# A change to a kernel

A Trainium2 kernel in raw Bass. Each change is traced through the code before it is run; then its result is given, and at the end why.

## The inputs

From the reference program:

~~~python
kernel_name = 'mk_xattn_seq_d2_seqx_r2_eb1a96'
~~~

The reference program's inputs, by name, type and shape:

~~~text
x: float32 [4, 1024, 1024]
ctx_2048: float32 [4, 64, 1024]
mask_Bx1xSxS2_ff0: float32 [4, 1, 1024, 64]
mask_BxS2_bf1: bool [4, 64]
L0_xattn_Wq: float32 [1024, 1024]
L0_xattn_bq: float32 [1024]
L0_xattn_Wk: float32 [1024, 256]
L0_xattn_bk: float32 [256]
L0_xattn_Wv: float32 [1024, 256]
L0_xattn_bv: float32 [256]
L0_xattn_Wo: float32 [1024, 1024]
L0_xattn_bo: float32 [1024]
L0_xattn_gamma: float32 [1024]
L0_xattn_beta: float32 [1024]
L1_xattn_Wq: float32 [1024, 1024]
L1_xattn_Wk: float32 [1024, 1024]
L1_xattn_Wv: float32 [1024, 1024]
L1_xattn_Wo: float32 [1024, 1024]
L1_xattn_ln_gamma: float32 [1024]
L1_xattn_ln_beta: float32 [1024]
L1_xattn_gate: float32 [1]
~~~

## The kernel

This version passes the check below. Parts that the changes do not touch are left out, as marked.

~~~python
from contextlib import ExitStack
import concourse.bass as bass
from concourse import mybir
F32 = mybir.dt.float32
F32R = mybir.dt.float32r
U8 = mybir.dt.uint8
ALU = mybir.AluOpType
ACT = mybir.ActivationFunctionType
AX_X = mybir.AxisListType.X
P = 128
BATCH, SEQ, D = 4, 1024, 1024
KEYS = 64
TOKENS = BATCH * SEQ
KT = D // P
BLK = 512
NBLK = TOKENS // BLK
TPB = BLK // P
NTILE = TOKENS // P
HALF = 512
H0, KVH0 = 32, 8
HD0 = D // H0
GRP = H0 // KVH0
# ... lines 23 to 28 left out
CTX = BATCH * KEYS
def f32(ap):
    return ap.bitcast(F32)
def three(nc, out, a, b, start, stop):
    nc.tensor.matmul(out, a[1], b[0], start=start, stop=False)
    nc.tensor.matmul(out, a[0], b[1], start=False, stop=False)
    return nc.tensor.matmul(out, a[0], b[0], start=False, stop=stop)
def row(ap, n):
    return ap.rearrange("(o n) -> o n", o=1).to_broadcast([P, n])
BASE = 17 * 1024
UNITS = NBLK * KT
SLOTS = 2 * NTILE
CHUNK = 256
NCHUNK = TOKENS // CHUNK
TAB, LEAD = 6, 4
def stored_in(u):
    v = u - 4 if u < UNITS + 2 else u - 5
    return [v] if 0 <= v < UNITS and u != UNITS + 2 else []
def after(eng, sem, n):
    if n > 0:
        eng.wait_ge(sem, n)
def program(nc, ps, ident, d, w):
    with ExitStack() as mem:
        def at(name, kb, shape, dt=F32):
            return nc.alloc_sbuf_tensor_at(name, shape, dt, offset=BASE + int(kb * 1024))
        def sem(name):
            return mem.enter_context(nc.semaphore("a_" + name))
        def sems(name, n):
            return [sem(f"{name}{i}") for i in range(n)]
# ... lines 58 to 64 left out
        wkr, wvr = at("wk0r", 168, [P, KT, KV0]), at("wv0r", 152, [P, KT, KV0])
        wk = [at("wk0h", 176, [P, KT, KV0], F32R), at("wk0l", 168, [P, KT, KV0], F32R)]
        wv = [at("wv0h", 184, [P, KT, KV0], F32R), at("wv0l", 152, [P, KT, KV0], F32R)]
        kst = [at(f"kst{h}", 136 + 2 * h, [P, BATCH, 2, KEYS], F32R) for h in range(2)]
        vst = [at(f"vst{r}", 140 + 2 * r, [P, KVH0, 2, HD0], F32R) for r in range(2)]
        kf, vf = at("kf", 202, [P, 2, CTX]), at("vf", 204, [P, 2, KV0])
        qs = [[at(f"qs{i}{x}", 152 + 4 * i + 2 * j, [P, TPB, P], F32R) for j, x in enumerate("hl")] for i in range(2)]
        kb = [at(f"kb{i}", 160 + 2 * i, [P, GRP, 2, KEYS], F32R) for i in range(2)]
        vb = [at(f"vb{i}", 164 + 2 * i, [P, 2, 2, P], F32R) for i in range(2)]
        pr = [at(f"pr{i}", 168 + 4 * i, [P, GRP, TPB, KEYS]) for i in range(2)]
        pTr = [at(f"pT{i}r", 176 + 8 * i, [P, 2, GRP, P]) for i in range(2)]
        pT = [[at(f"pT{i}h", 180 + 8 * i, [P, 2, GRP, P], F32R), at(f"pT{i}l", 176 + 8 * i, [P, 2, GRP, P], F32R)]
              for i in range(2)]
        ot = [at(f"ot{i}", 202 + 2 * i, [P, BLK]) for i in range(2)]
        mask = [at(f"mask{i}", 192 + i, [P, TPB, KEYS]) for i in range(2)]
        wor = at("wo0r", 64, [P, KT, D])
        wo = [at("wo0h", 0, [P, KT, D], F32R), at("wo0l", 64, [P, KT, D], F32R)]
        oc = [at(f"ocr{i}", o + 8, [P, KT, CHUNK]) for i, o in enumerate((128, 96))]
        oT = [[at(f"oc{i}h", o, [P, KT, CHUNK], F32R), at(f"oc{i}l", o + 8, [P, KT, CHUNK], F32R)]
              for i, o in enumerate((128, 96))]
# ... lines 85 to 99 left out
        def pieces(name, places):
            hi = [at(f"{name}{c}h", o, [P, 2, HALF], F32R) for c, o in enumerate(places)]
            lo = [at(f"{name}{c}l", o + 4, [P, 2, HALF], F32R) for c, o in enumerate(places)]
            return [hi, lo]
        A0 = (56, 112, 120, 152, 196, 160, 168, 180)
        A, B = pieces("A", A0), pieces("B", (0, 8, 16, 24, 64, 48, 40, 32))
# ... lines 106 to 116 left out
        def part(start, n):
            return small[:, start:start + n]
        bq, bk, bv_row, brow = part(0, KT), part(8, 2), at("bv", 128, [P, KV0]), at("brow", 129, [KT + 2, P])
# ... lines 120 to 124 left out
        rstd, nbias = part(118, 1), part(119, 1)
        gam1, bet1 = part(120, KT), part(128, KT)
        mx1, sm1, rs1, gate, gt = part(144, H1), part(160, H1), part(176, H1), part(192, 1), part(193, 1)
        Q = [ps[:, HALF * i:HALF * (i + 1)] for i in range(2)]
        S, TR = [ps[:, 1024:2048], ps[:, 2048:3072]], ps[:, 2048:3072]
        V = [ps[:, 3072 + HALF * i:][:, :HALF] for i in range(2)]
        C2 = ps[:, 0:2048]
        O, TT = Q, S[0]
        PJ = [TR[:, HALF * i:][:, :CTX] for i in range(2)]
        X = [V] + [[t[:, HALF * i:HALF * (i + 1)] for i in range(2)] for t in (TT, TR)]
        S1, O1 = [ps[:, 1024:2048], ps[:, 2048:3072]], V
        (ctx_ld, kv_ld0, kv_ld1, b_ld, bv_ld, b_turned, b_done, ones, ctx_t, ctx_hi, ctx_lo, kv_hi, kv_lo, k_done, v_done, kfull, k_hi, k_lo,
         vfull, v_hi, v_lo, kv_st, vv_st, wq_hi, wq_lo, x_turned, x_hi, x_lo, q_done, q_hi, q_lo, zeroed, mask_ld, scores,
         s_read, maxed, centered, exped, summed, recips, probs, p_turned, p_hi, p_lo, pv, o_ev) = (sem(n) for n in (
             "ctx_ld kv_ld0 kv_ld1 b_ld bv_ld b_turned b_done ones ctx_t ctx_hi ctx_lo kv_hi kv_lo k_done v_done kfull k_hi k_lo vfull v_hi "
             "v_lo kv_st vv_st wq_hi wq_lo x_turned x_hi x_lo q_done q_hi q_lo zeroed mask_ld scores s_read maxed centered "
             "exped summed recips probs p_turned p_hi p_lo pv o_ev").split())
        w_ld, x_ld, k_ld, v_ld, o_st = sems("w_ld", 4), sems("x_ld", 4), sems("k_ld", 2), sems("v_ld", 2), sems("o_st", 2)
        (wo_hi, wo_lo, c_ld, oc_hi, oc_lo, o_done, xbo, y_done, st_done, aggr, coef, applied, scaled, normed,
         wt_turned, wT_hi, wT_lo, w1_hi, w1_lo, wo1_turned, wo1_hi, wo1_lo, proj, bd_hi, bd_lo, outer, evac_a,
         evac_d) = (sem(n) for n in (
             "wo_hi wo_lo c_ld oc_hi oc_lo o_done xbo y_done st_done aggr coef applied scaled normed "
             "wt_turned wT_hi wT_lo w1_hi w1_lo wo1_turned wo1_hi wo1_lo proj bd_hi bd_lo outer evac_a evac_d").split())
# ... lines 148 to 166 left out
        def wq_early(u):
            return (2, 3) if u == 0 else ()
        def wq_late(u):
            return (4, 5) if u == 0 else (6,) if u == 3 else (7,) if u == 5 else ()
        def half(i):
            return slice(KT // 2 * i, KT // 2 * (i + 1))
        def next_x(u):
            t, g = divmod(u, KT)
            return 4 * (t + 1) + g // 2 if g % 2 == 0 and t + 1 < NBLK else None
        def wo_groups(u):
            return (u - (UNITS - 7),) if UNITS - 7 <= u < UNITS else ()
        def chunk0(u):
            i, r = divmod(u - 2 * KT - 14, 4)
            return i if 0 <= i < 4 and r == 0 else None
        def pairs(s):
            return range(3 * (s - 3), min(3 * (s - 2), 8))
        def place(f, r, i):
            pair, tile = 8 * f + r, 2 * ((8 * f + r) % 3) + i
            return ost_st[tile], 16 * (pair // 3)
        def table(h):
            return divmod(h - LEAD, TAB) if 0 <= h - LEAD < TAB * KT else (None, None)
        def load_x(eng, n):
            for a in range(4):
                eng.dma_start(xr[n % 4][32 * a:32 * (a + 1)], d["x"][P * n:P * (n + 1), 256 * a:256 * (a + 1)]
                              .rearrange("(t j) c -> j t c", t=TPB)).then_inc(x_ld[n % 4], 16)
        def sync(sp):
            def load_wq(c):
                sp.dma_start(wqr[:, :, 256 * c:256 * (c + 1)], w["Wq0"][:, 256 * c:256 * (c + 1)]
                             .rearrange("(p k) n -> p k n", k=KT)).then_inc(w_ld[c], 16)
            def load_wo(c):
                sp.dma_start(wor[:, :, 256 * c:256 * (c + 1)], w["Wo0"][:, 256 * c:256 * (c + 1)]
                             .rearrange("(k p) n -> p k n", p=P)).then_inc(w_ld[c], 16)
            def load_ctx(dst, done, rows=d["ctx"]):
                for b in range(BATCH):
                    sp.dma_start(dst[32 * b:32 * (b + 1)], rows[KEYS * b:KEYS * (b + 1), :]
                                 .rearrange("(r p) d -> p r d", r=2)).then_inc(done, 16)
            def store_norm():
                sp.wait_ge(n_applied, 2)
                for b in range(BATCH):
                    sp.dma_start(d["norm"][KEYS * b:KEYS * (b + 1), :].rearrange("(r p) d -> p r d", r=2),
                                 ctxe[32 * b:32 * (b + 1)]).then_inc(n_st, 16)
            def load_mask(t):
                sp.dma_start(mask[t % 2][:], d["mask"][BLK * t:BLK * (t + 1), :].rearrange("(p m) s -> p m s", m=TPB))\
                    .then_inc(mask_ld, 16)
# ... lines 211 to 234 left out
            def load_k(u):
                t, g = divmod(u, KT)
                for j in range(GRP):
                    sp.dma_start(f32(kb[u % 2][32 * j:32 * (j + 1), j]).rearrange("p x s -> p (x s)"),
                                 d["kv"][g // 4, t // 2, :, g % 4, :P]).then_inc(k_ld[u % 2], 16)
            def load_v(u):
                t, g = divmod(u, KT)
                for a in range(4):
                    sp.dma_start(f32(vb[u % 2][32 * a:32 * (a + 1), :, :, 32 * a:32 * (a + 1)]).rearrange("p c x d -> p (c x) d"),
                                 d["kv"][g // 4, t // 2, :, g % 4, P:].rearrange("p (q d) -> p q d", d=HD0))\
                        .then_inc(v_ld[u % 2], 16)
            def load_norm():
                for dst, name in ((gam1, "gamma1"), (bet1, "beta1")):
                    sp.dma_start(dst, w[name].rearrange("(p k) -> p k", k=KT)).then_inc(n_ld, 16)
            sp.wait_ge(zeroed, 4)
# ... lines 250 to 253 left out
            store_v()
            sp.wait_ge(vv_st, 16 * 4)
            load_v(0)
            load_v(1)
            def load_chunk(c):
                t, a = divmod(c, BLK // CHUNK)
                for i in range(2):
                    sp.wait_ge(o_st[i], 64 * 4 * (t + 1))
                after(sp, o_done, 4 * (c - 1))
                sp.dma_start(oc[c % 2][:], d["o"][t, :, :, CHUNK * a:CHUNK * (a + 1)].rearrange("g p c -> p g c"))\
                    .then_inc(oc_ld[c % 2], 16)
            def load_res(n):
                after(sp, y_done, 2 * (n - 1))
                sp.dma_start(xb[n % 2][:], d["x"][P * n:P * (n + 1), :]).then_inc(xb_ld[n % 2], 16)
            def load_wt(f):
                after(sp, wt_turned, 2 * f)
                for i, name in enumerate(("Wk1", "Wv1")):
                    for a in range(4):
                        sp.dma_start(wt[i][32 * a:32 * (a + 1)], w[name][P * f:P * (f + 1), 256 * a:256 * (a + 1)]
                                     .rearrange("(t j) c -> j t c", t=TPB)).then_inc(wt_ld[i], 16)
            def load_w1(f):
                if f == 0:
                    sp.wait_ge(pv, UNITS)
                    sp.wait_ge(n_turned, 2)
                after(sp, outer, 16 * (f - 1) + 8)
                sp.dma_start(wq1r[:], w["Wq1"][P * f:P * (f + 1), :]).then_inc(w1_ld[0], 16)
                sp.dma_start(wo1r[:], w["Wo1"].rearrange("(o p) c -> p o c", p=P)[:, :, P * f:P * (f + 1)])\
                    .then_inc(w1_ld[1], 16)
# ... lines 282 to 295 left out
            def store_x2(n):
                sp.wait_ge(normed, n + 1)
                sp.dma_start(d["x2"][P * n:P * (n + 1), :], y[n % 3][:]).then_inc(y_st[n % 3], 16)
            def slot(u):
                t, g = divmod(u, KT)
                if u == 64:
                    sp.wait_ge(q_done, UNITS)
                    for dst, name in ((bo0, "bo0"), (gam0, "gamma0"), (bet0, "beta0")):
                        sp.dma_start(dst[:], row(w[name], D)).then_inc(c_ld, 16)
                    load_chunk(1)
                    load_wt(0)
                if 1 <= u and u + 1 < UNITS:
                    sp.wait_ge(scores, u)
                    load_k(u + 1)
                if u < UNITS and (u == 1 or u and u % 2 == 0) and (n := 6 + u // 2) < NTILE:
                    sp.wait_ge(x_turned, n - 3)
                    load_x(sp, n)
                if 4 <= u <= UNITS + 1:
                    sp.wait_ge(pv, u - 3)
                    load_v(u - 2)
                if g == 2 and t + 1 < NBLK:
                    after(sp, s_read, 8 * t)
                    load_mask(t + 1)
                for v in stored_in(u):
                    sp.wait_ge(o_ev, v + 1)
                    for a in range(4):
                        sp.dma_start(d["o"][v // KT, v % KT].rearrange("(j p) c -> p j c", j=GRP)[:, :, P * a:P * (a + 1)],
                                     ot[v % 2][32 * a:32 * (a + 1)].rearrange("p (j c) -> p j c", j=GRP)).then_inc(o_st[v % 2], 16)
                if u == KT:
                    load_ctx(ctxe, n_ld)
                    load_norm()
                if u == 2 * KT + 9:
                    store_norm()
                if u == 2 * KT + 11:
                    sp.wait_ge(n_st, 64)
                    load_chunk(0)
                if u == UNITS - 8:
                    sp.wait_ge(q_done, UNITS - 8)
                    load_wo(0)
                if u == UNITS - 7:
                    load_wo(1)
                if u == UNITS - 4:
                    load_ctx(ctxn, n_back, d["norm"])
                if u == UNITS - 6:
                    load_wo(2)
                if u == UNITS - 5:
                    load_wo(3)
                if u == UNITS - 2:
                    load_res(0)
                    load_res(1)
# ... lines 346 to 365 left out
            def piece(src, c):
                n, q = divmod(c, 4)
                return src[256 * q:256 * (q + 1), HALF * n:HALF * (n + 1)].rearrange("(k p) n -> p k n", p=P)
            def piece_b(b, c, k):
                n, q = divmod(c, 4)
                return d["b"][b // 2].rearrange("f h (b p k) n -> (f h) b p k n", b=2, k=KT)\
                    [:, b % 2, :, 2 * q + k, HALF * n:HALF * (n + 1)]
            def turn_prob(u):
                sp.wait_ge(probs1, u + 1)
                sp.dma_start(d["p"][u % 2], prob[:].rearrange("p h s -> p (h s)")).then_inc(p1_st, 16)
            def load_pd(u):
                sp.wait_ge(p1_st, 16 * (u + 1))
                after(sp, p1_turned, u)
                for a in range(4):
                    sp.dma_start((pd if u else pd0)[32 * a:32 * (a + 1)], d["p"][u % 2, :, 256 * a:256 * (a + 1)]
                                 .rearrange("(t j) c -> j t c", t=TPB)).then_inc(pd_ld, 16)
            def load_a0(c):
                sp.dma_start(Ar[c][:], piece(d["a"][0], c)).then_inc(ab_ld[c // 2], 16)
# ... lines 384 to 391 left out
            def stored_x2(u):
                sp.wait_ge(y_st[u % 3], 16 * (u // 3 + 1))
            def load_xd(u):
                after(sp, x2_turned, u)
                stored_x2(u)
                for a in range(4):
                    sp.dma_start(xd[32 * a:32 * (a + 1)], d["x2"][P * u:P * (u + 1), 256 * a:256 * (a + 1)]
                                 .rearrange("(t j) c -> j t c", t=TPB)).then_inc(xd_ld, 16)
            def load_xt(u):
                stored_x2(u)
                sp.dma_start(xt[u % 2][:], d["x2"][P * u:P * (u + 1), :]).then_inc(x_ld[u % 4], 16)
# ... lines 403 to 460 left out
            def store_half(u, n):
                cols = slice(HALF * n, HALF * (n + 1))
                sp.wait_ge(out_done, 2 * u + n + 1)
                sp.dma_start(d["out"][P * u:P * (u + 1), cols], xt[u % 2][:, cols]).then_inc(stored[u % 4], 16)
            def store_out(u):
                sp.wait_ge(out_done, 2 * (u + 1))
                sp.dma_start(d["out"][P * u:P * (u + 1), :], xt[u % 2][:]).then_inc(stored[u % 4], 16)
# ... lines 468 to 479 left out
        def tensor(pe):
# ... lines 481 to 519 left out
            def slot(u):
                t, g = divmod(u, KT)
                def query(ks):
                    if ks[0] == 0:
                        if g == 0:
                            pe.wait_ge(x_lo, 4 * (t + 1))
                        after(pe, q_lo, u - 1)
                    for k in ks:
                        if t == 0 and k == 0:
                            pe.wait_ge(wq_lo, g + 1)
                        last = three(nc, Q[u % 2], [wq[x][:, k, P * g:P * (g + 1)] for x in (0, 1)],
                                     [xT[t % 2][x][:, k] for x in (0, 1)], k == 0, k == KT - 1)
                    if ks[-1] == KT - 1:
                        last.then_inc(q_done, 1)
                def values_of(v):
                    pe.wait_ge(p_lo, v + 1)
                    pe.wait_ge(v_ld[v % 2], 16 * 4 * (v // 2 + 1))
                    after(pe, o_ev, v - 1)
                    for c in range(2):
                        last = three(nc, V[v % 2], [vb[v % 2][:, c, x] for x in (0, 1)], [pT[v % 2][x][:, c].rearrange("p j n -> p (j n)") for x in (0, 1)],
                                     c == 0, c == 1)
                    last.then_inc(pv, 1)
                if u < UNITS:
                    query(range(0, 4))
                if 4 <= u < UNITS + 2:
                    values_of(u - 4)
                if u < UNITS:
                    query(range(4, 6))
                if 1 <= u <= UNITS:
                    v = u - 1
                    if u < UNITS:
                        pe.wait_ge(q_lo, v + 1)
                    pe.wait_ge(k_ld[v % 2], 16 * GRP * (v // 2 + 1))
                    after(pe, s_read, v - 1)
                    if v == 1:
                        pe.wait_ge(vfull, 2)
                    if u == UNITS:
                        half_tile(0, range(3))
                        pe.wait_ge(q_lo, v + 1)
                    for m in range(TPB):
                        last = three(nc, S[v % 2][:, 256 * m:256 * (m + 1)], [qs[v % 2][x][:, m] for x in (0, 1)],
                                     [kb[v % 2][:, :, x] for x in (0, 1)], True, True)
                    last.then_inc(scores, 1)
                if u < UNITS:
                    query(range(6, KT))
                else:
                    if u >= UNITS + SLOTS - 2:
                        logits(u - (UNITS + SLOTS - 2))
                    half_tile(u - UNITS, range(KT) if u > UNITS else range(3, KT))
                if 1 <= u - UNITS < 3:
                    turn_norm(u - UNITS - 1)
                if 2 <= u - UNITS < 4:
                    values_of(u - 4)
            def half_tile(h, ks):
                n, half = divmod(h, 2)
                c, a = divmod(n, 2)
                if ks[0] == 0:
                    if h % 4 == 0:
                        pe.wait_ge(oc_lo, 2 * c + 4)
                    if h < 2:
                        pe.wait_ge(wo_lo, 4 * (h + 1))
                    if h == 0:
                        pe.wait_ge(q_lo, UNITS - 1)
                    after(pe, y_done, h - 1)
                for k in ks:
                    last = three(nc, O[half], [oT[c % 2][x][:, k, P * a:P * (a + 1)] for x in (0, 1)],
                                 [wo[x][:, k, HALF * half:HALF * (half + 1)] for x in (0, 1)], k == 0, k == KT - 1)
                if ks[-1] == KT - 1:
                    last.then_inc(o_done, 1)
# ... lines 589 to 683 left out
        def scalar(act):
            def split_x(n):
                act.wait_ge(x_turned, n + 1)
                t, m = divmod(n, TPB)
                c = slice(P * m, P * (m + 1))
                nc.scalar.copy(xT[t % 2][0][:, :, c], xTr[t % 2][:, :, c]).then_inc(x_hi, 1)
            def split_wq(g):
                c = slice(P * g, P * (g + 1))
                act.wait_ge(w_ld[g // 2], 16)
                nc.scalar.copy(wq[0][:, :, c], wqr[:, :, c]).then_inc(wq_hi, 1)
            def split_wo(g):
                c = slice(P * g, P * (g + 1))
                act.wait_ge(w_ld[g // 2], 32)
                act.wait_ge(q_done, UNITS - KT + g + 1)
                nc.scalar.copy(wo[0][:, :, c], wor[:, :, c]).then_inc(wo_hi, 1)
            def norm_rows(r):
                act.wait_ge(n_coef, 5)
                nc.scalar.activation(ctxe[:, r], ctxe[:, r], ACT.Identity, scale=crstd[:, r:r + 1], bias=cnb[:, r:r + 1])\
                    .then_inc(n_applied, 1)
# ... lines 703 to 740 left out
            for r in range(2):
                act.wait_ge(vfull, r + 1)
                nc.scalar.copy(vst[r][:, :, 0, :], vf[:, r].rearrange("p (g d) -> p g d", g=KVH0)).then_inc(v_hi, 1)
            act.wait_ge(b_done, 1)
            def slot(u):
                if 2 <= u < UNITS + 2:
                    v = u - 2
                    act.wait_ge(centered, v + 1)
                    e = pr[v % 2][:].rearrange("p j m s -> p (j m s)")
                    nc.scalar.activation(e, e, ACT.Exp).then_inc(exped, 1)
                if u < UNITS:
                    for g in wq_early(u):
                        split_wq(g)
                    if (n := next_x(u)) is not None:
                        split_x(n)
                    for g in wo_groups(u):
                        split_wo(g)
                for v in stored_in(u):
                    act.wait_ge(pv, v + 1)
                    after(act, o_st[v % 2], 64 * (v // 2))
                    nc.scalar.copy(ot[v % 2][:].rearrange("p (j i m) -> p j i m", j=GRP, m=TPB),
                                   V[v % 2].rearrange("p (j m i) -> p j i m", j=GRP, m=TPB)).then_inc(o_ev, 1)
                if u < UNITS:
                    act.wait_ge(q_done, u + 1)
                    after(act, scores, u - 1)
                    nc.scalar.activation(qs[u % 2][0][:], Q[u % 2].rearrange("p (n m) -> p m n", m=TPB), ACT.Identity,
                                         bias=bq[:, u % KT:u % KT + 1]).then_inc(q_hi, 1)
                    for g in wq_late(u):
                        split_wq(g)
                    if u == UNITS - 1:
                        split_wo(KT - 1)
                    if u - 2 * KT in (6, 7):
                        norm_rows(u - 2 * KT - 6)
                if u in (UNITS + 1, UNITS + 2):
                    norm_columns(u - (UNITS + 1))
                if 2 <= u < UNITS + 2:
                    v = u - 2
                    act.wait_ge(p_turned, v + 1)
                    nc.scalar.copy(pT[v % 2][0][:], pTr[v % 2][:]).then_inc(p_hi, 1)
                if (i := chunk0(u)) is not None:
                    chunk_hi(0, i, 2)
            def chunk_hi(c, i, size=4):
                act.wait_ge(oc_ld[c % 2], 16 * (c // 2 + 1))
                after(act, o_done, 4 * (c - 1))
                nc.scalar.copy(oT[c % 2][0][:, size * i:size * (i + 1)], oc[c % 2][:, size * i:size * (i + 1)]).then_inc(oc_hi, 1)
            def affine(n):
                act.wait_ge(coef, 4 * (n + 1))
                nc.scalar.activation(y[n % 3][:], y[n % 3][:], ACT.Identity, scale=rstd, bias=nbias).then_inc(applied, 1)
            def diagonal(f, i):
                act.wait_ge(proj, 2 * f + i + 1)
                after(act, outer, 16 * (f - 1) + 8 * (i + 1))
                nc.scalar.copy(bd[i][0][:].rearrange("p b (r i) -> p b r i", r=2),
                               PJ[i].rearrange("p (r b i) -> p b r i", r=2, b=BATCH)).then_inc(bd_hi, 1)
# ... lines 794 to 797 left out
                def split_wt(f, i):
                    act.wait_ge(wt_turned, 2 * f + i + 1)
                    after(act, proj, 2 * f + i)
                    nc.scalar.copy(wT[0][:], wTr[:]).then_inc(wT_hi, 1)
# ... lines 802 to 835 left out
            def split_a0(c):
                act.wait_ge(ab_ld[c // 2], 32)
                nc.scalar.copy(A[0][c][:], Ar[c][:]).then_inc(a_hi, 1)
# ... lines 839 to 858 left out
            def split_x2(u):
                act.wait_ge(x2_turned, u + 1)
                nc.scalar.copy(x2T[0][:], x2r[:]).then_inc(x2_hi, 1)
            def exponential(u):
                act.wait_ge(centered1, u + 1)
                nc.scalar.activation(prob[:], prob[:], ACT.Exp).then_inc(exped1, 1)
            def prob_hi(u):
                act.wait_ge(p1_turned, u + 1)
                after(act, o1_done, 2 * (u - 1))
                nc.scalar.copy(probT[u % 2][0][:], probr[u % 2][:]).then_inc(p1_hi, 1)
# ... lines 869 to 916 left out
        def vector(dve):
            def turn_x(n):
                t, m = divmod(n, TPB)
                dve.wait_ge(x_ld[n % 4], 64 * (n // 4 + 1))
                after(dve, q_done, KT * (t - 1))
                nc.vector.transpose(xTr[t % 2][:, :, P * m:P * (m + 1)].rearrange("p k (t j) -> p t k j", t=TPB),
                                    xr[n % 4][:].rearrange("p t (i k) -> p t k i", k=KT)).then_inc(x_turned, 1)
# ... lines 924 to 929 left out
            def split_ctx(dst, i, n):
                dve.wait_ge(ctx_hi, n)
                nc.vector.tensor_tensor(dst[1][:, 2 * i:2 * i + 2, :], C2[:, HALF * i:HALF * (i + 1)]
                                        .rearrange("p (k c) -> p k c", k=2), f32(dst[0][:, 2 * i:2 * i + 2, :]),
                                        ALU.subtract).then_inc(ctx_lo, 1)
            def split_wq(g):
                c = slice(P * g, P * (g + 1))
                dve.wait_ge(wq_hi, g + 1)
                nc.vector.tensor_tensor(wq[1][:, :, c], wqr[:, :, c], f32(wq[0][:, :, c]), ALU.subtract).then_inc(wq_lo, 1)
            def split_wo(g):
                c = slice(P * g, P * (g + 1))
                dve.wait_ge(wo_hi, g + 1)
                nc.vector.tensor_tensor(wo[1][:, :, c], wor[:, :, c], f32(wo[0][:, :, c]), ALU.subtract).then_inc(wo_lo, 1)
            def norm_stats(i):
                r, n = divmod(i, 2)
                dve.wait_ge(n_ld, 32 + 64)
                nc.vector.bn_stats(cst[:, r, n], ctxe[:, r, HALF * n:HALF * (n + 1)]).then_inc(n_stat, 1)
# ... lines 947 to 968 left out
            for r in range(2):
                dve.wait_ge(v_hi, r + 1)
                nc.vector.tensor_tensor(vst[r][:, :, 1, :], vf[:, r].rearrange("p (g d) -> p g d", g=KVH0),
                                        f32(vst[r][:, :, 0, :]), ALU.subtract).then_inc(v_lo, 1)
            def slot(u):
                if 1 <= u <= UNITS and (n := next_x(u - 1)) is not None:
                    split_x(n)
                if 2 <= u < UNITS + 2:
                    v = u - 2
                    dve.wait_ge(exped, v + 1)
                    nc.vector.tensor_reduce(sm, pr[v % 2][:].rearrange("p j m s -> p (j m) s"), AX_X, ALU.add)\
                        .then_inc(summed, 1)
                    dve.wait_ge(summed, v + 1)
                    after(dve, probs, v)
                    nc.vector.reciprocal(rs, sm).then_inc(recips, 1)
                if u < UNITS and (n := next_x(u)) is not None:
                    turn_x(n)
                for g in wq_early(u):
                    split_wq(g)
                if u == 2 * KT + 2:
                    dve.wait_ge(n_stat, 4)
                    for r in range(2):
                        nc.vector.bn_aggr(cmv[:, r], cst[:, r]).then_inc(n_aggr, 1)
                if 1 <= u <= UNITS:
                    v = u - 1
                    t = v // KT
                    p = pr[v % 2]
                    if v % KT == 0:
                        dve.wait_ge(mask_ld, 16 * (t + 1))
                    dve.wait_ge(scores, v + 1)
                    nc.vector.tensor_tensor(p[:].rearrange("p j m s -> p m j s"),
                                            S[v % 2].rearrange("p (m j s) -> p m j s", m=TPB, j=GRP),
                                            mask[t % 2][:].unsqueeze(2).to_broadcast([P, TPB, GRP, KEYS]), ALU.add)\
                        .then_inc(s_read, 1)
                    dve.wait_ge(s_read, v + 1)
                    after(dve, centered, v)
                    nc.vector.tensor_reduce(mx, p[:].rearrange("p j m s -> p (j m) s"), AX_X, ALU.max).then_inc(maxed, 1)
                if 2 <= u < UNITS + 2:
                    v = u - 2
                    dve.wait_ge(probs, v + 1)
                    after(dve, pv, v - 1)
                    nc.vector.transpose(pTr[v % 2][:].rearrange("p b j n -> p b (j n)").rearrange("p b (h i) -> p h b i", i=32),
                                        pr[v % 2][:].rearrange("p j m (b i) -> p (j m) b i", b=2)).then_inc(p_turned, 1)
                if u < UNITS:
                    dve.wait_ge(q_hi, u + 1)
                    nc.vector.scalar_tensor_tensor(out=qs[u % 2][1][:], in0=Q[u % 2].rearrange("p (n m) -> p m n", m=TPB), scalar=bq[:, u % KT:u % KT + 1],
                                                   in1=f32(qs[u % 2][0][:]), op0=ALU.add, op1=ALU.subtract).then_inc(q_lo, 1)
                for g in wq_late(u):
                    split_wq(g)
                for g in wo_groups(u):
                    split_wo(g)
                if u == UNITS - 1:
                    split_wo(KT - 1)
                if u in range(KT + 3, KT + 11, 2):
                    norm_stats((u - KT - 3) // 2)
                if (i := chunk0(u - 1)) is not None:
                    dve.wait_ge(oc_hi, i + 1)
                    nc.vector.tensor_tensor(oT[0][1][:, 2 * i:2 * i + 2], oc[0][:, 2 * i:2 * i + 2],
                                            f32(oT[0][0][:, 2 * i:2 * i + 2]), ALU.subtract).then_inc(oc_lo, 1)
                if u == UNITS:
                    v = UNITS - 2
                    dve.wait_ge(p_hi, v + 1)
                    nc.vector.tensor_tensor(pT[v % 2][1][:], pTr[v % 2][:], f32(pT[v % 2][0][:]), ALU.subtract).then_inc(p_lo, 1)
            def gamma(n):
                dve.wait_ge(applied, n + 1)
                nc.vector.tensor_tensor(y[n % 3][:], y[n % 3][:], gam0[:], ALU.mult).then_inc(scaled, 1)
            def diagonal(f, i):
                dve.wait_ge(bd_hi, 2 * f + i + 1)
                nc.vector.tensor_tensor(bd[i][1][:].rearrange("p b (r i) -> p b r i", r=2),
                                        PJ[i].rearrange("p (r b i) -> p b r i", r=2, b=BATCH),
                                        f32(bd[i][0][:]).rearrange("p b (r i) -> p b r i", r=2), ALU.subtract).then_inc(bd_lo, 1)
            def out_slot(h):
                n, half = divmod(h, 2)
                if h == 0:
                    dve.wait_ge(c_ld, 48)
                def split_wt(f, i):
                    dve.wait_ge(wT_hi, 2 * f + i + 1)
                    nc.vector.tensor_tensor(wT[1][:], wTr[:], f32(wT[0][:]), ALU.subtract).then_inc(wT_lo, 1)
                f, s = table(h)
                if f is not None and s == 0:
                    split_wt(f, 0)
                f, s = table(h - 1)
                if f is not None:
# ... lines 1052 to 1056 left out
                    elif s == 2:
                        dve.wait_ge(wo1_hi, f + 1)
                        nc.vector.tensor_tensor(woT[1][:], TT, f32(woT[0][:]), ALU.subtract).then_inc(wo1_lo, 1)
                        diagonal(f, 1)
                if half == 0 and n:
# ... lines 1062 to 1064 left out
                if half == 0:
                    dve.wait_ge(xbo, n + 1)
                    after(dve, y_st[n % 3], 16 * (n // 3))
                nc.vector.tensor_tensor(y[n % 3][:, cols], O[half], xb[n % 2][:, cols], ALU.add).then_inc(y_done, 1)
                dve.wait_ge(y_done, h + 1)
                if half == 0:
# ... lines 1071 to 1101 left out
            def low(which, b, c):
                dve.wait_ge(b_hi if which else a_hi, B0.index(c) + 1 if which and b == 0 else KT * b + c + 1)
                M = B if which else A
                src = Ar[c] if b == 0 and which == 0 else raw[c]
                nc.vector.tensor_tensor(M[1][c][:], src[:], f32(M[0][c][:]), ALU.subtract).then_inc(b_loo if which else a_loo, 1)
            def turn_x2(u):
                dve.wait_ge(xd_ld, 64 * (u + 1))
                after(dve, keys, u)
                nc.vector.transpose(x2r[:].rearrange("p k (t j) -> p t k j", t=TPB),
                                    xd[:].rearrange("p t (i k) -> p t k i", k=KT)).then_inc(x2_turned, 1)
# ... lines 1112 to 1120 left out
            def total(u):
                dve.wait_ge(exped1, u + 1)
                nc.vector.tensor_reduce(sm1, prob[:], AX_X, ALU.add).then_inc(summed1, 1)
                dve.wait_ge(summed1, u + 1)
                nc.vector.reciprocal(rs1, sm1).then_inc(recips1, 1)
# ... lines 1126 to 1132 left out
            def prob_lo(u):
                dve.wait_ge(p1_hi, u + 1)
                nc.vector.tensor_tensor(probT[u % 2][1][:], probr[u % 2][:], f32(probT[u % 2][0][:]), ALU.subtract).then_inc(p1_lo, 1)
            def turn_prob(u):
                dve.wait_ge(pd_ld, 64 * (u + 1))
                after(dve, o1_done, 2 * (u - 1))
                nc.vector.transpose(probr[u % 2][:].rearrange("p k (t j) -> p t k j", t=TPB),
                                    (pd if u else pd0)[:].rearrange("p t (i k) -> p t k i", k=KT)).then_inc(p1_turned, 1)
# ... lines 1141 to 1203 left out
        def gpsimd(pool):
# ... lines 1205 to 1215 left out
            for i in range(2):
                pool.wait_ge(kv_hi, i + 1)
                nc.gpsimd.tensor_tensor(wk[1][:, half(i)], wkr[:, half(i)], f32(wk[0][:, half(i)]), ALU.subtract).then_inc(kv_lo, 1)
            for i in range(2):
                pool.wait_ge(kv_hi, i + 3)
                nc.gpsimd.tensor_tensor(wv[1][:, half(i)], wvr[:, half(i)], f32(wv[0][:, half(i)]), ALU.subtract).then_inc(kv_lo, 1)
            def norm_coefficients(step):
                if step == 0:
                    pool.wait_ge(n_aggr, 2)
                    nc.gpsimd.tensor_scalar(crstd, cmv[:, :, 1], EPS1, None, ALU.add).then_inc(n_coef, 1)
                elif step == 1:
                    pool.wait_ge(n_coef, 1)
                    for r in range(2):
                        nc.gpsimd.tensor_tensor(crstd[:, r:r + 1], crstd[:, r:r + 1], mhalf, ALU.pow).then_inc(n_coef, 1)
                else:
                    pool.wait_ge(n_coef, 3)
                    for r in range(2):
                        nc.gpsimd.tensor_scalar(cnb[:, r:r + 1], cmv[:, r, 0:1], crstd[:, r:r + 1], -1.0, ALU.mult, ALU.mult)\
                            .then_inc(n_coef, 1)
            def norm_lo(i):
                pool.wait_ge(n_hi, i + 1)
                nc.gpsimd.tensor_tensor(normT[1][:, 4 * i:4 * i + 4], normTr[:, 4 * i:4 * i + 4],
                                        f32(normT[0][:, 4 * i:4 * i + 4]), ALU.subtract).then_inc(n_lo, 1)
            def slot(u):
                def heads(v):
                    return pr[v % 2][:].rearrange("p j m s -> p (j m) s")
                if 3 <= u < UNITS + 3 and u != UNITS + 1:
                    v = u - 3
                    pool.wait_ge(p_hi, v + 1)
                    nc.gpsimd.tensor_tensor(pT[v % 2][1][:], pTr[v % 2][:], f32(pT[v % 2][0][:]), ALU.subtract).then_inc(p_lo, 1)
                if 2 <= u < UNITS + 2:
                    v = u - 2
                    pool.wait_ge(recips, v + 1)
                    nc.gpsimd.tensor_tensor(heads(v), heads(v), rs.unsqueeze(2).to_broadcast([P, TPB * GRP, KEYS]), ALU.mult)\
                        .then_inc(probs, 1)
                if 1 <= u <= UNITS:
                    v = u - 1
                    pool.wait_ge(maxed, v + 1)
                    nc.gpsimd.tensor_tensor(heads(v), heads(v), mx.unsqueeze(2).to_broadcast([P, TPB * GRP, KEYS]), ALU.subtract)\
                        .then_inc(centered, 1)
                if u - 2 * KT in (3, 4, 5):
                    norm_coefficients(u - 2 * KT - 3)
                if u in (UNITS + 3, UNITS + 4):
                    norm_lo(u - (UNITS + 3))
            def chunk_lo(c, i):
                part_ = slice(4 * i, 4 * (i + 1))
                pool.wait_ge(oc_hi, 2 * c + 2 + i + 1)
                nc.gpsimd.tensor_tensor(oT[c % 2][1][:, part_], oc[c % 2][:, part_], f32(oT[c % 2][0][:, part_]),
                                        ALU.subtract).then_inc(oc_lo, 1)
            def residual(n):
                pool.wait_ge(xb_ld[n % 2], 16 * (n // 2 + 1))
                nc.gpsimd.tensor_tensor(xb[n % 2][:], xb[n % 2][:], bo0[:], ALU.add).then_inc(xbo, 1)
            def coefficients(n):
                pool.wait_ge(aggr, n + 1)
# ... lines 1270 to 1276 left out
            def beta(n):
                pool.wait_ge(scaled, n + 1)
                nc.gpsimd.tensor_tensor(y[n % 3][:], y[n % 3][:], bet0[:], ALU.add).then_inc(normed, 1)
# ... lines 1280 to 1305 left out
            def low(which, b, c):
                pool.wait_ge(b_hi if which else a_hi, KT * b + c + 1)
                M = B if which else A
                src = Ar[c] if b == 0 and which == 0 else raw[c]
                nc.gpsimd.tensor_tensor(M[1][c][:], src[:], f32(M[0][c][:]), ALU.subtract).then_inc(b_loe if which else a_loe, 1)
            def split_x2(u):
                pool.wait_ge(x2_hi, u + 1)
                nc.gpsimd.tensor_tensor(x2T[1][:], x2r[:], f32(x2T[0][:]), ALU.subtract).then_inc(x2_lo, 1)
            def prob_lo(u):
                pool.wait_ge(p1_hi, u + 1)
                nc.gpsimd.tensor_tensor(probT[u % 2][1][:], probr[u % 2][:], f32(probT[u % 2][0][:]), ALU.subtract).then_inc(p1_lo, 1)
            def center(u):
                pool.wait_ge(maxed1, u + 1)
                nc.gpsimd.tensor_tensor(prob[:], prob[:], mx1.unsqueeze(2).to_broadcast([P, H1, KEYS]), ALU.subtract)\
                    .then_inc(centered1, 1)
            def scale(u):
                pool.wait_ge(recips1, u + 1)
                nc.gpsimd.tensor_tensor(prob[:], prob[:], rs1.unsqueeze(2).to_broadcast([P, H1, KEYS]), ALU.mult)\
                    .then_inc(probs1, 1)
            def prepare(h):
                if h == SLOTS - 5:
                    split_x2(0)
# ... lines 1328 to 1353 left out
        with nc.Block() as block:
            @block.sync
            def _(sp):
                sync(sp)
            @block.tensor
            def _(pe):
                tensor(pe)
            @block.scalar
            def _(act):
                scalar(act)
            @block.vector
            def _(dve):
                vector(dve)
            @block.gpsimd
            def _(pool):
                gpsimd(pool)
def build(nc, i, out):
    d = {
        "o": nc.dram_tensor("o_scratch", [NBLK, KT, P, BLK], F32).ap(),
        "x2": nc.dram_tensor("x2_scratch", [TOKENS, D], F32).ap(),
        "kv": nc.dram_tensor("kv_scratch", [2, BATCH, HD0, GRP, 2 * P], F32).ap(),
        "a": nc.dram_tensor("a_scratch", [BATCH, D, D], F32).ap(),
        "b": nc.dram_tensor("b_scratch", [BATCH // 2, KT, 2, P, D], F32).ap(),
        "x": i["x"].rearrange("b s d -> (b s) d"),
        "ctx": i["ctx_2048"].rearrange("b s d -> (b s) d"),
        "p": nc.dram_tensor("p_scratch", [2, P, D], F32).ap(),
        "norm": nc.dram_tensor("norm_scratch", [CTX, D], F32).ap(),
        "km": i["mask_BxS2_bf1"],
        "gate": i["L1_xattn_gate"],
        "out": out.rearrange("b s d -> (b s) d"),
        "mask": i["mask_Bx1xSxS2_ff0"].rearrange("b o s k -> (b o s) k"),
    }
    w = {"Wk1": i["L1_xattn_Wk"], "Wv1": i["L1_xattn_Wv"], "Wq1": i["L1_xattn_Wq"], "Wo1": i["L1_xattn_Wo"],
         "gamma1": i["L1_xattn_ln_gamma"], "beta1": i["L1_xattn_ln_beta"]}
    for n in ("Wq", "Wk", "Wv", "Wo", "bq", "bk", "bv", "bo", "gamma", "beta"):
        w[n + "0"] = i["L0_xattn_" + n]
    with ExitStack() as mem:
        ident = mem.enter_context(nc.sbuf_tensor("ident", [P, P], F32))
        ps = mem.enter_context(nc.psum_tensor("ps", [P, 8 * HALF], F32))
        program(nc, ps, ident, d, w)
_INS = ['x', 'ctx_2048', 'mask_Bx1xSxS2_ff0', 'mask_BxS2_bf1', 'L0_xattn_Wq', 'L0_xattn_bq', 'L0_xattn_Wk',
# ... lines 1395 to 1397 left out
def kernel(**inputs):
# ... lines 1399 to 1404 left out
    for name in _INS:
        a = _np.ascontiguousarray(inputs[name])
        arrays[f"in_{name}_dram"] = a
        args[name] = nc.dram_tensor(f"in_{name}_dram", a.shape, _mybir.dt.from_np(a.dtype), kind="ExternalInput").ap()
    out = nc.dram_tensor("out_0_dram", (BATCH, SEQ, D), F32, kind="ExternalOutput").ap()
# ... lines 1410 to 1413 left out
~~~

## The check

Each version is built for the chip and then run in the instruction-level simulator with its race detector on. The run must end, and the outputs must be finite and agree with the reference within bounds. A version can fail by a data race, a semaphore race, a deadlock, NaN or inf, wrong values, a read of memory that it has not written, or a refusal by the build. The simulator fills memory that was never written with NaN and refuses most reads of bytes that still belong to an earlier tile. The race detector takes semaphore waits and drains, with what follows from them, as order. Queue order serves between TensorE's matmuls and transposes, except in the row-tile case below; on another engine it does not order a compute instruction's write after an earlier compute instruction's read, whatever the distance. It also counts as data races, when nothing orders them, two engines on one PSUM bank and 32-partition quadrant, reads included; two matmuls from different row tiles of one tiling mode into one bank and quadrant; and two Pool instructions in which different Q7 cores both read or both write the same 16 partitions, the cores being counted from each operand's start partition. A wait on an engine's compute instruction covers its earlier compute instructions. Most reads of SBUF or PSUM bytes last written under another tensor's name are refused, padding included.

## Change 1, to the kernel above

~~~diff
--- before.py
+++ after.py
@@ -68,14 +68,14 @@
         kst = [at(f"kst{h}", 136 + 2 * h, [P, BATCH, 2, KEYS], F32R) for h in range(2)]
         vst = [at(f"vst{r}", 140 + 2 * r, [P, KVH0, 2, HD0], F32R) for r in range(2)]
         kf, vf = at("kf", 202, [P, 2, CTX]), at("vf", 204, [P, 2, KV0])
-        qs = [[at(f"qs{i}{x}", 152 + 4 * i + 2 * j, [P, TPB, P], F32R) for j, x in enumerate("hl")] for i in range(2)]
+        qs = [at(f"qs{x}", 152 + 2 * j, [P, TPB, P], F32R) for j, x in enumerate("hl")]
         kb = [at(f"kb{i}", 160 + 2 * i, [P, GRP, 2, KEYS], F32R) for i in range(2)]
-        vb = [at(f"vb{i}", 164 + 2 * i, [P, 2, 2, P], F32R) for i in range(2)]
+        vb = [at(f"vb{i}", 164 + 2 * i, [P, 2, 2, 2, HD0], F32R) for i in range(2)]
         pr = [at(f"pr{i}", 168 + 4 * i, [P, GRP, TPB, KEYS]) for i in range(2)]
         pTr = [at(f"pT{i}r", 176 + 8 * i, [P, 2, GRP, P]) for i in range(2)]
         pT = [[at(f"pT{i}h", 180 + 8 * i, [P, 2, GRP, P], F32R), at(f"pT{i}l", 176 + 8 * i, [P, 2, GRP, P], F32R)]
               for i in range(2)]
-        ot = [at(f"ot{i}", 202 + 2 * i, [P, BLK]) for i in range(2)]
+        ot = [at(f"ot{i}", o, [P, 2, BLK]) for i, o in enumerate((202, 156))]
         mask = [at(f"mask{i}", 192 + i, [P, TPB, KEYS]) for i in range(2)]
         wor = at("wo0r", 64, [P, KT, D])
         wo = [at("wo0h", 0, [P, KT, D], F32R), at("wo0l", 64, [P, KT, D], F32R)]
@@ -128,6 +128,7 @@
         Q = [ps[:, HALF * i:HALF * (i + 1)] for i in range(2)]
         S, TR = [ps[:, 1024:2048], ps[:, 2048:3072]], ps[:, 2048:3072]
         V = [ps[:, 3072 + HALF * i:][:, :HALF] for i in range(2)]
+        VV = ps[:, 3072:4096]
         C2 = ps[:, 0:2048]
         O, TT = Q, S[0]
         PJ = [TR[:, HALF * i:][:, :CTX] for i in range(2)]
@@ -135,10 +136,10 @@
         S1, O1 = [ps[:, 1024:2048], ps[:, 2048:3072]], V
         (ctx_ld, kv_ld0, kv_ld1, b_ld, bv_ld, b_turned, b_done, ones, ctx_t, ctx_hi, ctx_lo, kv_hi, kv_lo, k_done, v_done, kfull, k_hi, k_lo,
          vfull, v_hi, v_lo, kv_st, vv_st, wq_hi, wq_lo, x_turned, x_hi, x_lo, q_done, q_hi, q_lo, zeroed, mask_ld, scores,
-         s_read, maxed, centered, exped, summed, recips, probs, p_turned, p_hi, p_lo, pv, o_ev) = (sem(n) for n in (
+         s_read, maxed, centered, exped, summed, recips, probs, p_turned, p_hi, p_lo, pv, o_ev, o_sum) = (sem(n) for n in (
              "ctx_ld kv_ld0 kv_ld1 b_ld bv_ld b_turned b_done ones ctx_t ctx_hi ctx_lo kv_hi kv_lo k_done v_done kfull k_hi k_lo vfull v_hi "
              "v_lo kv_st vv_st wq_hi wq_lo x_turned x_hi x_lo q_done q_hi q_lo zeroed mask_ld scores s_read maxed centered "
-             "exped summed recips probs p_turned p_hi p_lo pv o_ev").split())
+             "exped summed recips probs p_turned p_hi p_lo pv o_ev o_sum").split())
         w_ld, x_ld, k_ld, v_ld, o_st = sems("w_ld", 4), sems("x_ld", 4), sems("k_ld", 2), sems("v_ld", 2), sems("o_st", 2)
         (wo_hi, wo_lo, c_ld, oc_hi, oc_lo, o_done, xbo, y_done, st_done, aggr, coef, applied, scaled, normed,
          wt_turned, wT_hi, wT_lo, w1_hi, w1_lo, wo1_turned, wo1_hi, wo1_lo, proj, bd_hi, bd_lo, outer, evac_a,
@@ -240,7 +241,7 @@
             def load_v(u):
                 t, g = divmod(u, KT)
                 for a in range(4):
-                    sp.dma_start(f32(vb[u % 2][32 * a:32 * (a + 1), :, :, 32 * a:32 * (a + 1)]).rearrange("p c x d -> p (c x) d"),
+                    sp.dma_start(f32(vb[u % 2][32 * a:32 * (a + 1), :, :, a % 2]).rearrange("p c x d -> p (c x) d"),
                                  d["kv"][g // 4, t // 2, :, g % 4, P:].rearrange("p (q d) -> p q d", d=HD0))\
                         .then_inc(v_ld[u % 2], 16)
             def load_norm():
@@ -257,8 +258,7 @@
             load_v(1)
             def load_chunk(c):
                 t, a = divmod(c, BLK // CHUNK)
-                for i in range(2):
-                    sp.wait_ge(o_st[i], 64 * 4 * (t + 1))
+                sp.wait_ge(o_sum, 16 * (t + 1))
                 after(sp, o_done, 4 * (c - 1))
                 sp.dma_start(oc[c % 2][:], d["o"][t, :, :, CHUNK * a:CHUNK * (a + 1)].rearrange("g p c -> p g c"))\
                     .then_inc(oc_ld[c % 2], 16)
@@ -318,9 +318,11 @@
                     load_mask(t + 1)
                 for v in stored_in(u):
                     sp.wait_ge(o_ev, v + 1)
-                    for a in range(4):
-                        sp.dma_start(d["o"][v // KT, v % KT].rearrange("(j p) c -> p j c", j=GRP)[:, :, P * a:P * (a + 1)],
-                                     ot[v % 2][32 * a:32 * (a + 1)].rearrange("p (j c) -> p j c", j=GRP)).then_inc(o_st[v % 2], 16)
+                    for i, name in enumerate(("o", "ol")):
+                        for a in range(2):
+                            rows = slice(64 * i + 32 * a, 64 * i + 32 * (a + 1))
+                            sp.dma_start(d[name][v // KT, v % KT].rearrange("(j p) (h a c) -> p h a j c", j=GRP, h=2, a=2)[:, :, a],
+                                         ot[v % 2][rows].rearrange("p h (j c) -> p h j c", j=GRP)).then_inc(o_st[v % 2], 16)
                 if u == KT:
                     load_ctx(ctxe, n_ld)
                     load_norm()
@@ -534,17 +536,17 @@
                 def values_of(v):
                     pe.wait_ge(p_lo, v + 1)
                     pe.wait_ge(v_ld[v % 2], 16 * 4 * (v // 2 + 1))
-                    after(pe, o_ev, v - 1)
-                    for c in range(2):
-                        last = three(nc, V[v % 2], [vb[v % 2][:, c, x] for x in (0, 1)], [pT[v % 2][x][:, c].rearrange("p j n -> p (j n)") for x in (0, 1)],
-                                     c == 0, c == 1)
+                    after(pe, o_ev, v)
+                    for n, (c, x) in enumerate(((0, 1), (0, 0), (1, 1), (1, 0))):
+                        for h in range(2):
+                            rows = slice(64 * h, 64 * (h + 1))
+                            last = nc.tensor.matmul(V[h], vb[v % 2][rows, c].rearrange("p x a d -> p (x a d)"),
+                                                    pT[v % 2][x][rows, c].rearrange("p j n -> p (j n)"), start=n == 0, stop=n == 3)
                     last.then_inc(pv, 1)
                 if u < UNITS:
-                    query(range(0, 4))
+                    query(range(0, 6))
                 if 4 <= u < UNITS + 2:
                     values_of(u - 4)
-                if u < UNITS:
-                    query(range(4, 6))
                 if 1 <= u <= UNITS:
                     v = u - 1
                     if u < UNITS:
@@ -557,8 +559,11 @@
                         half_tile(0, range(3))
                         pe.wait_ge(q_lo, v + 1)
                     for m in range(TPB):
-                        last = three(nc, S[v % 2][:, 256 * m:256 * (m + 1)], [qs[v % 2][x][:, m] for x in (0, 1)],
-                                     [kb[v % 2][:, :, x] for x in (0, 1)], True, True)
+                        for n, (x, y) in enumerate(((1, 0), (0, 1), (0, 0))):
+                            for r in range(2):
+                                rows = slice(64 * r, 64 * (r + 1))
+                                last = nc.tensor.matmul(S[v % 2].rearrange("p (j m s) -> p j m s", j=GRP, m=TPB)[:, 2 * r:2 * r + 2, m], qs[x][rows, m],
+                                                        kb[v % 2][rows, 2 * r:2 * r + 2, y], start=n == 0, stop=n == 2)
                     last.then_inc(scores, 1)
                 if u < UNITS:
                     query(range(6, KT))
@@ -758,12 +763,12 @@
                 for v in stored_in(u):
                     act.wait_ge(pv, v + 1)
                     after(act, o_st[v % 2], 64 * (v // 2))
-                    nc.scalar.copy(ot[v % 2][:].rearrange("p (j i m) -> p j i m", j=GRP, m=TPB),
-                                   V[v % 2].rearrange("p (j m i) -> p j i m", j=GRP, m=TPB)).then_inc(o_ev, 1)
+                    nc.scalar.copy(ot[v % 2][:].rearrange("p h (j i m) -> p (h j) i m", j=GRP, m=TPB),
+                                   VV.rearrange("p (j m i) -> p j i m", j=2 * GRP, m=TPB)).then_inc(o_ev, 1)
                 if u < UNITS:
                     act.wait_ge(q_done, u + 1)
-                    after(act, scores, u - 1)
-                    nc.scalar.activation(qs[u % 2][0][:], Q[u % 2].rearrange("p (n m) -> p m n", m=TPB), ACT.Identity,
+                    after(act, scores, u)
+                    nc.scalar.activation(qs[0][:], Q[u % 2].rearrange("p (n m) -> p m n", m=TPB), ACT.Identity,
                                          bias=bq[:, u % KT:u % KT + 1]).then_inc(q_hi, 1)
                     for g in wq_late(u):
                         split_wq(g)
@@ -996,9 +1001,9 @@
                     if v % KT == 0:
                         dve.wait_ge(mask_ld, 16 * (t + 1))
                     dve.wait_ge(scores, v + 1)
-                    nc.vector.tensor_tensor(p[:].rearrange("p j m s -> p m j s"),
-                                            S[v % 2].rearrange("p (m j s) -> p m j s", m=TPB, j=GRP),
-                                            mask[t % 2][:].unsqueeze(2).to_broadcast([P, TPB, GRP, KEYS]), ALU.add)\
+                    nc.vector.tensor_tensor(p[:].rearrange("p j m s -> p j (m s)"),
+                                            S[v % 2].rearrange("p (j c) -> p j c", j=GRP),
+                                            mask[t % 2][:].rearrange("p m s -> p (m s)").unsqueeze(1).to_broadcast([P, GRP, TPB * KEYS]), ALU.add)\
                         .then_inc(s_read, 1)
                     dve.wait_ge(s_read, v + 1)
                     after(dve, centered, v)
@@ -1011,8 +1016,8 @@
                                         pr[v % 2][:].rearrange("p j m (b i) -> p (j m) b i", b=2)).then_inc(p_turned, 1)
                 if u < UNITS:
                     dve.wait_ge(q_hi, u + 1)
-                    nc.vector.scalar_tensor_tensor(out=qs[u % 2][1][:], in0=Q[u % 2].rearrange("p (n m) -> p m n", m=TPB), scalar=bq[:, u % KT:u % KT + 1],
-                                                   in1=f32(qs[u % 2][0][:]), op0=ALU.add, op1=ALU.subtract).then_inc(q_lo, 1)
+                    nc.vector.scalar_tensor_tensor(out=qs[1][:], in0=Q[u % 2].rearrange("p (n m) -> p m n", m=TPB), scalar=bq[:, u % KT:u % KT + 1],
+                                                   in1=f32(qs[0][:]), op0=ALU.add, op1=ALU.subtract).then_inc(q_lo, 1)
                 for g in wq_late(u):
                     split_wq(g)
                 for g in wo_groups(u):
@@ -1042,6 +1047,8 @@
                 if h == 0:
                     dve.wait_ge(c_ld, 48)
                 def split_wt(f, i):
+                    if f == 0 and i == 0:
+                        dve.wait_ge(o_st[1], 64 * UNITS // 2)
                     dve.wait_ge(wT_hi, 2 * f + i + 1)
                     nc.vector.tensor_tensor(wT[1][:], wTr[:], f32(wT[0][:]), ALU.subtract).then_inc(wT_lo, 1)
                 f, s = table(h)
@@ -1239,6 +1246,12 @@
             def slot(u):
                 def heads(v):
                     return pr[v % 2][:].rearrange("p j m s -> p (j m) s")
+                if u >= KT + 5 and u % KT == 5 and (u - 5) // KT <= NBLK:
+                    t = (u - 5) // KT - 1
+                    for i in range(2):
+                        pool.wait_ge(o_st[i], 64 * 4 * (t + 1))
+                    nc.gpsimd.dma_start(*(d[name][t].rearrange("g p c -> (g p c)").rearrange("(q e) -> q e", q=4 * P) for name in ("o", "ol")),
+                                        accum_op=ALU.add, max_dma_last_dim=4096).then_inc(o_sum, 16)
                 if 3 <= u < UNITS + 3 and u != UNITS + 1:
                     v = u - 3
                     pool.wait_ge(p_hi, v + 1)
@@ -1370,6 +1383,7 @@
 def build(nc, i, out):
     d = {
         "o": nc.dram_tensor("o_scratch", [NBLK, KT, P, BLK], F32).ap(),
+        "ol": nc.dram_tensor("ol_scratch", [NBLK, KT, P, BLK], F32).ap(),
         "x2": nc.dram_tensor("x2_scratch", [TOKENS, D], F32).ap(),
         "kv": nc.dram_tensor("kv_scratch", [2, BATCH, HD0, GRP, 2 * P], F32).ap(),
         "a": nc.dram_tensor("a_scratch", [BATCH, D, D], F32).ap(),
~~~

### Trace

1. Hunks in order.
 - `qs` becomes one hi/lo pair at 152 and 154. `vb` shrinks to `[P, 2, 2, 2, HD0]`. `ot` becomes two `[P, 2, BLK]` tiles at 202 and 156.
 - `VV` names banks 6 and 7. Semaphore `o_sum` is new.
 - `load_v` writes column block `a % 2`. `load_chunk` waits on `o_sum` in place of `o_st`.
 - The store writes `o` and a new DRAM tensor `ol`.
 - `values_of` uses 64-row matmuls into `V[h]` and waits `o_ev` for v. The query split is 0-5, then 6-7. Scores use 64-row matmuls with a j-m-s layout.
 - ACT evacuates `VV` and waits `scores` for u. DVE reads the new layout and writes `qs[1]`. `split_wt` gains a wait on `o_st[1]`.
 - Pool gains an accumulating DMA from `ol` into `o` with `.then_inc(o_sum, 16)`.

2. Space. Each `ot` tile is 2*512*4 = 4096 B. `ot[0]` covers 202-206, the span of the former pair. With BASE 17 the end is 223 KiB, unchanged. `ot[1]` covers 156-160, the former `qs1` pair. `vb` drops to 1024 B within its old place.

3. Do `ot` writes hit live bytes? `ot[0]` now covers `vf` (204) already at v=0. ACT waits `pv` 1, and PE waited `v_ld[0]` 64. SP issued `load_v(0)` only after `vv_st` 64, the stores of `vst`, which are made from `vf`. The waits inside `store_v` are left out. `ot[1]` at 156 covers old `wv0l` bytes; its first write is v=1, after `pv` 2, which follows the same value chain. The copy fills all 1024 floats, so no old name is read.

4. Single `qs`. ACT at unit u waits `scores` u, so unit u-1's matmuls are done. At u=0 there is none. At u=1 `scores` 1 comes from PE slot 1, before `query(range(6, KT))` gives `q_done` 2. At u=63 `scores` 63 comes from PE slot 63. DVE waits `q_hi`, issued after that wait, so its write to `qs[1]` is covered. Unit 63 is scored at slot 64 after `q_lo` 64. No cycle and no overwrite.

5. Scores. For r=0, rows 0-63, j=0,1: floats 0-511 of S, one bank. For r=1, rows 64-127, j=2,3: the second bank. Each matmul writes [128, 2, 64]. Row tile r therefore always owns bank r of S, and no two row tiles share a bank. Within a bank the groups m=0..3 run one after the other, so a `start` that clears the bank's bits finds no open group. This matches the Trainium skill's PSUM page on zero regions. The products (1,0), (0,1), (0,0) equal those of `three`. The dropped rows held zeros for those j. DVE sees j with 256 columns (m s), and the mask broadcast over j matches.

6. Values. The stationary `vb[rows, c]` has 2*2*32 = 128 columns: partitions 0-63 give hi, 64-127 give lo. Moving is 512 columns. h=0 writes bank 6, h=1 bank 7, so row tiles keep apart. Start comes at n=0 and stop at n=3 per bank. Off-diagonal blocks need zeros; the `zeroed` memsets are left out. The sum of hi and lo rows is formed later by DMA, and a lo by lo term is only an extra small term.

7. V reuse. `values_of(0)` writes both banks at slot 4. Scores at v=1 already waited `vfull` 2. For v=30 it waits `o_ev` 30, given in ACT slot 33. For v=63 (PE slot 67) it needs `o_ev` 63, from ACT slot 67, which needs `pv` 63 from PE slot 66. `half_tile(3)` precedes it in the PE queue. The printed lines close no cycle.

8. Evacuation and store. `VV` as (j m i) with j=8 becomes i m inside each (h j). The stores take 32 partitions, h, j and c=128, into columns 256h + 128a + c, which is head 2h+a. Four DMAs of 16 give 64 per unit, so `64 * (v // 2)` still holds.

9. `split_wt` wait: 64*32 = 2048 equals 32 odd units of 64. The last comes from SP slot 68 after `o_ev` 64, needing only PE slot 67. The order around `out_slot(4)` is partly left out, but nothing printed makes SP wait for it.

10. Pool DMA trips. u=13 gives t=0, u=21 t=1, u=69 t=7. For t=0, `o_st[i]` 256 covers v=0..7. Can v=8 or 9 help fill that? ACT's copy of v=8 waits `o_st[0]` 256 and v=9 waits `o_st[1]` 256, so no. The view has 512 rows of 1024 floats. It is issued from Pool, which the Trainium skill's DMA page requires for accumulate, and both sides are DRAM. Whether Pool's `slot` is called at u=69 is left out.

11. Does `o_sum` name a particular DMA? SP at slot 27 runs `sp.wait_ge(o_sum, 16 * (t + 1))` with t=0, so 16. Pool has by then possibly issued t=0 (u=13) and t=1 (u=21), both with `.then_inc(o_sum, 16)`. Between them Pool waits only `o_st`, `p_hi`, `recips` and `maxed`. None of these depends on `o_sum`: its sole waiter in the printed code is `load_chunk`, first reached at slot 27. Nothing therefore orders DMA 0's completion before DMA 1's issue.

12. Could the queue supply that order? The Trainium skill's DMA page says a DMA's 16 increments come from engines finishing independently. Two DMAs in flight on one semaphore can thus pass a wait before the first has landed, and sharing a queue does not order them. The value 16 could be reached as 15 from DMA 0 plus 1 from DMA 1. `load_chunk(0)` would then read `d["o"][0]` while the accumulate still writes it. The same holds for `load_chunk(1)` at slot 64, whose 16 was already open to seven DMAs.

13. Comparison with other semaphores: `mask_ld` 16 at v=0 is not open this way. Mask 1 is issued after `scores` 2, which needs `q_lo` 2, which follows DVE's `mask_ld` wait. `o_st` is gated by ACT, as in step 10. `o_sum` has no such gate.

14. Weighing. Arithmetic, banks, `qs` reuse and `ot` reuse hold on the printed lines. The open fault is `o_sum`: increments of several unordered DMAs can meet the wait for 16, with an unprotected read of `o` behind it. The forecast is a semaphore race, first met around slots 21-27. The remaining doubt is whether the detector treats successive Pool-queue DMAs as ordered.

Verdict before the run: it fails with a semaphore race (chance of passing: 24 in 100).

### Result

The version failed with a semaphore race.

~~~text
SemaphoreRace: SP (I-747) waits for semaphore $146 a_o_sum >= 16, which can be met by Pool (I-17685) (incremented it to 16) and also by Pool (I-17741) (incremented it to 32): on hardware the wait may pass after either.
~~~

## Trying a fix

Step 11 found this fault. SP (I-747) waits for `a_o_sum` >= 16, and Pool's second DMA (I-17741, to 32) is unordered with its first (I-17685, to 16). Each DMA must follow its predecessor's completion; one wait in Pool's `slot` covers every `load_chunk` wait.

~~~diff
--- before.py
+++ after.py
@@ -1249,4 +1249,5 @@
                 if u >= KT + 5 and u % KT == 5 and (u - 5) // KT <= NBLK:
                     t = (u - 5) // KT - 1
+                    after(pool, o_sum, 16 * t)
                     for i in range(2):
                         pool.wait_ge(o_st[i], 64 * 4 * (t + 1))
~~~

Each later accumulate is now issued after all increments below its own have landed, so any wait for `16 * (t + 1)` names one set of DMAs. The earlier DMA waits for nothing issued later, so the new wait closes no cycle, and no count changes. The remaining risk is a fault hidden so far in the tail: Pool's call at u=69, or the reuse of 156-160 and 202-206 after the last stores, both resting on left-out lines. Chance of passing: 80 in 100.

The patched version passed the check.

The run confirms that the added wait satisfies the check; the patched version was not run on a chip. The patch cures the fault. It gives up any overlap of two accumulating DMAs, and Pool's later work in the slot waits too. "Each DMA must follow its predecessor's completion" is too strong: one semaphore per token block, where the kernel has that many free, would also separate the counts. The tail's left-out lines caused no failure here.

## Why change 1 failed

The deciding rule is on the Trainium skill's DMA page: up to 16 engines finish a DMA independently, so two DMAs in flight on one semaphore can pass a wait early. Before the change, `load_chunk` waited for `o_st`, whose later stores were held back by ACT's `after(act, o_st[v % 2], 64 * (v // 2))`.

A chip could be harmed: `load_chunk(0)` could read `d["o"][0]` while part lacks its `ol` half. How often is unknown.

The trace in hindsight. The forecast was right. Steps 11 and 12 decided it.

Step 11 has one false phrase: "Between them Pool waits only `o_st`, `p_hi`, `recips` and `maxed`". Slots 19 and 20 also call `norm_coefficients`, which waits for `n_aggr` 2 and `n_coef` 1. Neither follows from `o_sum`, so the conclusion stands.

Step 8 is false where it says that columns 256h + 128a + c are "head 2h+a". The columns of `d["o"][t, g]` are the 512 tokens of a block, and 2h+a numbers a group of 128 of them. The head is `j`, in the rows `(j p)`. The placement of the data is as step 8 gives it, so the forecast does not turn on this.

The result settles the doubt in step 14 for this wait: the detector does not take the increments of these two Pool-queue DMAs on `o_sum` as ordered. The pass of the patched version settles, for the check, the parts in steps 3, 6, 7, 9 and 10 that rested on left-out lines: `store_v`, the zeroing, the slot order and the call at u = 69. No second fault was named.

To carry over. When a change adds a series of DMAs that increment one semaphore and a consumer waits for an intermediate multiple of 16, check that each DMA that the wait does not count is issued only after that wait, or after the full count of the DMAs that it does count. Waits on the DMA's inputs give that order only where the inputs' producer had itself waited for the count, as ACT does for `o_st`, or had waited, directly or through other engines, for work that follows such a wait; a shared issuing queue does not give it.
